# Gated cross-attention block with top-two routed and shared expert feed-forward

A Trainium2 kernel in raw Bass, and a series of changes to it. Each change is traced through the code, then its result is given.

The kernel handles 4,096 tokens as 32 tiles of 128, in a software pipeline whose step function is replayed on the scalar, GpSimd, vector and tensor queues while sync loads tokens and weights. Attention updates `x_res`, the normalised rows go to `rows_all`, and the vector engine picks two experts per token in batches of eight tiles. GpSimd scatters the rows into the DRAM tensor `routed` by slot; sync then loads 256-row blocks, the tensor engine multiplies them by the chosen expert's weights, and GpSimd scatters the answers into `results`. The shared expert runs in eight groups of four tiles, five of them before the routed blocks and three from the last block on, and `combine` adds the weighted routed results. Counted semaphores order the engines and the DMAs, and PSUM banks and SBUF regions are reused between phases.

## The inputs

The reference program's inputs, by name, type and shape:

~~~text
x: float32 [64, 64, 128]
ctx_1024: float32 [64, 64, 128]
g_xattn: float32 [1]
g_ffn: float32 [1]
L0_xattn_Wq: float32 [1024, 128]
L0_xattn_Wk: float32 [1024, 128]
L0_xattn_Wv: float32 [1024, 128]
L0_xattn_Wu: float32 [128, 1024]
L0_xattn_bu: float32 [128]
L0_xattn_qn_w: float32 [64]
L0_xattn_qn_b: float32 [64]
L0_xattn_kn_w: float32 [64]
L0_xattn_kn_b: float32 [64]
L0_ffn_Wg: float32 [128, 8]
L0_ffn_W1: float32 [8, 128, 512]
L0_ffn_b1: float32 [8, 512]
L0_ffn_W2: float32 [8, 512, 128]
L0_ffn_b2: float32 [8, 128]
L0_ffn_Ws1: float32 [128, 512]
L0_ffn_bs1: float32 [512]
L0_ffn_Ws2: float32 [512, 128]
L0_ffn_bs2: float32 [128]
~~~

## The kernel

This version passes the check below. Parts that the changes do not touch are left out, as marked.

~~~python
import concourse.bass as bass
from concourse import mybir
from contextlib import ExitStack
F32 = mybir.dt.float32
F32R = mybir.dt.float32r
BF16 = mybir.dt.bfloat16
I32 = mybir.dt.int32
U32 = mybir.dt.uint32
ALU = mybir.AluOpType
ACT = mybir.ActivationFunctionType
AX = mybir.AxisListType
P = 128
B, S, D = 64, 64, 128
HEADS, HD = 16, 64
INNER = HEADS * HD
TOKENS = B * S
TILES = TOKENS // P
PAIRS = HEADS // 2
E, FF = 8, 512
NX = E + 1
CH = FF // P
GT = 4
CK = 4
GROUPS = TILES // GT
GN = GT * P
EARLY = 5
ROW = D + 2
BT = 8
NB = TILES // BT
XD = 4
RT = 256
SUB = RT // P
REGION = TOKENS + RT
NT = 2 * TOKENS // RT + E - 1
SPARE = E - 1
LN_EPS = 1e-5
TOPK_EPS = 1e-9
SHARED = 0.1
def flamingo_block(nc, x, xT, ctxT, g_xattn, g_ffn, wqT, wkT, wvT, wuT, bu, qn_w, qn_b, kn_w, kn_b,
                   wg, w1, b1, w2, b2, ws1, bs1, ws2, bs2, out):
    with ExitStack() as stack:
        def sb(name, shape, dt=F32):
            return stack.enter_context(nc.sbuf_tensor(name, shape, dt))
        def bank(name):
            return stack.enter_context(nc.psum_tensor(name, [P, 512], F32))
        def sem(name):
            return stack.enter_context(nc.semaphore(name))
        def halves(name):
            return [sem(f"{name}{j}") for j in range(2)]
# ... lines 50 to 138 left out
        sched_i = sb("sched_i", [P, 2, NT], I32)
        cnt_i = sb("cnt_i", [P, E], I32)
        cnt_f = sb("cnt_f", [P, E])
        i32s = sb("i32s", [P, 256], I32)
        PADS = (E + SPARE) * SUB
        pad_i = sb("pad_i", [P, PADS], I32)
        pad = spo[:, 0:E * SUB * ROW].rearrange("p (e a n) -> p e a n", e=E, a=SUB)
        pad_s = v_sb[:, :, :].rearrange("p a n -> p (a n)")[:, 0:SPARE * SUB * ROW].rearrange("p (k n) -> p k n", n=ROW)
        xs_in = v_sb[:, :, :].rearrange("p a n -> p (a n)")[:, 0:4 * SUB * ROW].rearrange("p (k a n) -> p k a n", k=4, a=SUB)
        xs_hi, xs_lo = (spare_lo[:, 4 * GN + 2 * RT * u:4 * GN + 2 * RT * (u + 1)].rearrange("p (k n) -> p k n", k=2) for u in range(2))
        xs_ix = sb("xs_ix", [P, 4, SUB], I32)
        w1_now = spare_hi[:, 0:4 * FF].rearrange("p (k u n) -> p k u n", k=2, u=2)
        hT = qk_T[:, :, :, :].rearrange("p a b n -> p (a b n)")[:, 0:2 * CH * RT].rearrange("p (u c n) -> p u c n", u=2, c=CH)
        yb = o_T[:, :, :, :].rearrange("p a b n -> p (a b n)")[:, 0:4 * SUB * D].rearrange("p (k a n) -> p k a n", k=4, a=SUB)
        third_parts = spare_hi[:, 4 * FF:4 * FF + 2 * GN].rearrange("p (u n) -> p u n", u=2)
        homes = [(late, u) for u in range(3)]
        homes += [(xc_in[:, :, :, :].rearrange("p a b n -> p (a b n)"), u) for u in range(2)]
        homes += [(rows_all[:, :, :].rearrange("p t n -> p (t n)"), u) for u in range(GROUPS - 5)]
# ... lines 157 to 179 left out
        norm_ready, nt_done, rT_ready, lg_done, lg_ready, wg_in = (
            sem(n) for n in ("norm_ready", "nt_done", "rT_ready", "lg_done", "lg_ready", "wg_in"))
        f_step, f_sub, f_exp, f_top, f_e1, f_cnt, f_rank, f_taken, f_slot, f_sent = (
            sem(n) for n in ("f_step", "f_sub", "f_exp", "f_top", "f_e1", "f_cnt", "f_rank", "f_taken", "f_slot", "f_sent"))
        f_t, f_hi, f_lo, h_done, act_ready, fy_done, f_x2 = (sem(n) for n in ("f_t", "f_hi", "f_lo", "h_done", "act_ready", "fy_done", "f_x2"))
        w1hi_ready = sem("w1hi_ready")
        ffw_ready, bias_in, gp_const, pad_zero, pad_ready, run0 = (
            sem(n) for n in ("ffw_ready", "bias_in", "gp_const", "pad_zero", "pad_ready", "run0"))
        sc_step, cnt_ready, sched_ready, padded = sem("sc_step"), sem("cnt_ready"), sem("sched_ready"), sem("padded")
        r_in = [sem(f"r_in{k}") for k in range(4)]
        r_t, r_hi, r_lo, r_ix, r_w, r_h, r_act, r_y, r_yb = (
            sem(n) for n in ("r_t", "r_hi", "r_lo", "r_ix", "r_w", "r_h", "r_act", "r_y", "r_yb"))
        r_sent = [sem(f"r_sent{k}") for k in range(4)]
        o_in, o_a, o_b = [sem(f"o_in{g}") for g in range(GROUPS)], sem("o_a"), sem("o_b")
        o_w = sem("o_w")
        o_stored = sem("o_stored")
        routed = nc.dram_tensor("routed", [E * REGION + SPARE * RT, ROW], F32, kind="Internal").ap()
        results = nc.dram_tensor("results", [2 * TOKENS + 2 * PADS * P, D], F32, kind="Internal").ap()
        block = stack.enter_context(nc.Block())
        LAST = TILES - 1
        SCATTER_LAG = 15
        ROUTE_LAG = 11
        RANKS_AT = 2
        def steps(step):
            for s in range(-5, TILES):
                step(s)
        W1_PARTS = (slice(0, 176), slice(176, 352), slice(352, FF))
        W1_FIRST = 3
        W1_STEPS = range(W1_FIRST, W1_FIRST + NX * len(W1_PARTS))
        def w1_part(s):
            e, part = divmod(s - W1_FIRST, len(W1_PARTS))
            return e, W1_PARTS[part]
        def has(t):
            return 0 <= t < TILES
        def token_columns(t):
            at = t % CK * P
            return xc_in[:, t // CK % 2, :, at:at + P], 32 * (t // CK // 2 + 1)
        def eps_of(n, t):
            return eps_q[:, t % 4:t % 4 + 1] if n == 0 else eps[:, 1, 0:1]
        def batch_at(s, lag):
            b, at = divmod(s - lag, BT)
            return (b, at) if 0 <= b < NB - 1 else (None, 0)
        def r_slot(n):
            return n % 4, 16 * (n // 4 + 1)
        def parts(g):
            return third_parts if g == EARLY + 2 else g_parts[:, g % 2, :, :]
        def row_bank(n):
            return ps[7 - n % 2]
        def shared_banks(g):
            first = 2 * ((NT - 2) % 2) if g >= EARLY else 0
            return [ps[(first + c) % CH] for c in range(CH)]
        def result_bank(g):
            return ps[6 + (g - EARLY) % 2] if g >= EARLY else ps[6]
        def tile_of(a, t):
            return a[:, t, :] if isinstance(t, int) else a[:, bass.ds(t, 1), :].rearrange("p a d -> p (a d)")
        def col_of(a, t):
            return a[:, t:t + 1] if isinstance(t, int) else a[:, bass.ds(t, 1)]
        @block.sync
        def _(sp):
            first = TILES // 8
            def load_tokens(c):
                for n, src in enumerate((xT, ctxT)):
                    sp.dma_start(xc_in[:, c % 2, n, :], src[:, c * CK * P:(c + 1) * CK * P]).then_inc(c_loaded[c % 2], 16)
            sp.dma_start(w_raw[:, 1, :], wkT).then_inc(w_in[1], 16)
            sp.dma_start(w_raw[:, 0, :], wqT).then_inc(w_in[0], 16)
            load_tokens(0)
            sp.dma_start(x_res[:, 0:first, :], x[:, 0:first, :]).then_inc(x_first, 16)
            sp.dma_start(w_raw[:, 2, :], wvT).then_inc(w_in[2], 16)
            sp.dma_start(bu_b[:, :], bu.rearrange("(a n) -> a n", a=1).partition_broadcast(P).rearrange("p a n -> p (a n)")).then_inc(const_in, 16)
# ... lines 249 to 251 left out
            sp.dma_start(tgbs2[:, :], bs2.rearrange("(a n) -> a n", a=1).partition_broadcast(P).rearrange("p a n -> p (a n)")).then_inc(const_in, 16)
            sp.dma_start(x_res[:, first:TILES, :], x[:, first:TILES, :]).then_inc(x_in, 16)
            sp.dma_start(wu_sb[:, :, :], wuT.rearrange("(c p) n -> p c n", p=P)).then_inc(wu_in, 16)
            def load_expert(e):
                if e >= 2:
                    sp.wait_ge(ffw_ready, len(W1_PARTS) * (e - 1))
                sp.dma_start(w1_raw[:, e % 2, :], w1[e, :, :] if e < E else ws1).then_inc(w1_in[e % 2], 16)
            def load_experts():
# ... lines 260 to 267 left out
            load_experts()
            for s in range(TILES):
                c, at = divmod(s, CK)
                if at == 0 and c + 2 < TILES // CK:
                    sp.wait_ge(xlo_ready, CK * (c + 1))
                    load_tokens(c + 2)
                e, part = divmod(s - W1_FIRST, len(W1_PARTS))
                if part == len(W1_PARTS) - 1 and 2 <= e + 2 < NX:
                    load_expert(e + 2)
            sp.dma_start(b1_cols[:, :], b1).then_inc(bias_in, 16)
            sp.dma_start(b2_all[:, :, :].rearrange("p e n -> p (e n)"), b2.rearrange("(a e) n -> a (e n)", a=1).partition_broadcast(P).rearrange("p a n -> p (a n)")).then_inc(bias_in, 16)
            sp.wait_ge(pad_ready, 2)
            sp.dma_start(routed[E * REGION:E * REGION + SPARE * RT, :].rearrange("(p k) n -> p k n", p=P), pad_s).then_inc(padded, 16)
            sp.wait_ge(cnt_ready, 1)
            for e in range(E):
                count = sp.value_load(cnt_i[0:1, e:e + 1], min_val=0, max_val=TOKENS)
                sp.dma_start(routed[bass.ds(count + e * REGION, RT), :].rearrange("(p a) n -> p a n", p=P), pad[:, e, :, :]).then_inc(padded, 16)
            sp.wait_ge(sched_ready, 1)
            sp.wait_ge(padded, 16 * (E + 1))
            sp.wait_ge(f_sent, 16 * 2 * TILES)
            for n in range(NT):
                b4, landed = r_slot(n)
                row = sp.value_load(sched_i[0:1, 1, n:n + 1], min_val=0, max_val=E * REGION + (SPARE - 1) * RT)
                if n >= 4:
                    sp.wait_ge(r_t, n - 3)
                    sp.wait_ge(r_ix, n - 3)
                sp.dma_start(xs_in[:, b4, :, :], routed[bass.ds(row, RT), :].rearrange("(p a) n -> p a n", p=P)).then_inc(r_in[b4], 16)
            for k in range(4):
                sp.wait_ge(r_sent[k], 16 * SUB * len(range(k, NT, 4)))
            res_v = results[0:2 * TOKENS, :].rearrange("(p t c) d -> p t c d", p=P, c=2)
            for g in range(GROUPS):
# ... lines 299 to 304 left out
        def _(sc):
# ... lines 306 to 310 left out
            def split_tokens(t):
                tokens, loaded = token_columns(t)
                sc.wait_ge(c_loaded[t // CK % 2], loaded)
                if t >= XD:
                    sc.wait_ge(v_done[1], t - XD + 1)
                nc.scalar.activation(xc_hi[:, t % XD, :, :], tokens, ACT.Copy).then_inc(xhi_ready, 1)
            def high_part(t):
                if has(t) and t >= 1:
                    split_tokens(t)
            def split_weight(n, j, value):
                sc.wait_ge(w_centred, value)
                nc.scalar.activation(w_hi[:, n, j * 512:(j + 1) * 512], w_raw[:, n, j * 512:(j + 1) * 512], ACT.Copy).then_inc(w_hi_ready, 1)
# ... lines 323 to 383 left out
            def expert_weights(s):
                if s in W1_STEPS:
                    e, cols = w1_part(s)
                    sc.wait_ge(w1_in[e % 2], 16 * (e // 2 + 1))
                    nc.scalar.activation(w1_hi[:, e, cols], w1_raw[:, e % 2, cols], ACT.Copy).then_inc(w1hi_ready, 1)
# ... lines 389 to 402 left out
            def expert_exponentials(b):
                sc.wait_ge(f_sub, b + 1)
                nc.scalar.activation(ge, gp, ACT.Exp).then_inc(f_exp, 1)
            def second_exponentials(b):
                sc.wait_ge(f_top, b + 1)
                nc.scalar.activation(e1, top, ACT.Exp).then_inc(f_e1, 1)
# ... lines 409 to 419 left out
            def step(s):
                square(1, 1, s + 1)
                transposed(1, 0, s)
                square(1, 0, s + 1)
                transposed(1, 1, s)
                values(1, s)
                high_part(s + 4)
                expert_weights(s)
                probabilities(0, s - 1)
                probabilities(1, s - 1)
                log_variance(1, s + 1)
                inverse_root(1, s + 1)
                square(0, 0, s + 2)
                outputs(0, s - 1)
                outputs(1, s - 1)
                square(0, 1, s + 2)
                transposed(0, 0, s + 1)
                transposed(0, 1, s + 1)
                exponential(s)
                route(s, ROUTE_LAG)
                log_variance(0, s + 2)
                inverse_root(0, s + 2)
                row_features(s - 3)
                values(0, s + 1)
# ... lines 444 to 463 left out
            def row_hi(n):
                sc.wait_ge(r_t, n + 1)
                if n >= 2:
                    sc.wait_ge(r_h, 2 * (n - 1))
                nc.scalar.activation(xs_hi[:, n % 2, :], row_bank(n)[:, 0:RT], ACT.Copy).then_inc(r_hi, 1)
            def row_silu(n):
                expert = sc.value_load(sched_i[0:1, 0, n:n + 1], min_val=0, max_val=E - 1)
                if n >= 2:
                    sc.wait_ge(r_y, n - 1)
                for c in range(CH):
                    if c % 2 == 0:
                        sc.wait_ge(r_h, 2 * n + c // 2 + 1)
                    nc.scalar.activation(hT[:, n % 2, c, :], ps[2 * (n % 2) + c // 2][:, (c % 2) * RT:(c % 2 + 1) * RT], ACT.Silu,
                                         bias=b1_cols[:, bass.ds(expert * CH + c, 1)]).then_inc(r_act, 1)
            sc.wait_ge(sched_ready, 1)
            sc.wait_ge(bias_in, 32)
            row_hi(0)
            row_hi(1)
# ... lines 482 to 499 left out
        def _(gp_):
            nc.gpsimd.memset(ident[:, :], 0.0).then_inc(ones_ready, 1)
            gp_.wait_ge(ones_ready, 1)
            nc.gpsimd.affine_select(out=ident[:, :], in_=ident[:, :], compare_op=ALU.not_equal, fill=1.0,
                                    base=0, pattern=[[-1, P]], channel_multiplier=1).then_inc(ident_ready, 1)
            gp_.wait_ge(ident_ready, 1)
            nc.gpsimd.tensor_scalar(centre[:, :], ident[:, :], -1.0 / P, None, ALU.add).then_inc(centre_ready, 1)
            nc.gpsimd.memset(expo[:, :, :], -0.5).then_inc(expo_ready, 1)
            nc.gpsimd.memset(eps[:, :, :], LN_EPS).then_inc(expo_ready, 1)
            nc.gpsimd.iota(first_i[:, :], pattern=[[-1, E]], base=E, channel_multiplier=0).then_inc(expo_ready, 1)
            nc.gpsimd.iota(ebase_i[:, :], pattern=[[REGION, E]], base=0, channel_multiplier=0).then_inc(expo_ready, 1)
            nc.gpsimd.iota(tok_i[:, :], pattern=[[2, TILES]], base=0, channel_multiplier=2 * TILES).then_inc(expo_ready, 1)
            nc.gpsimd.iota(i32s[:, 0:NT], pattern=[[1, NT]], base=0, channel_multiplier=0).then_inc(expo_ready, 1)
            nc.gpsimd.iota(i32s[:, 128:128 + TOKENS // RT], pattern=[[RT, TOKENS // RT]], base=0, channel_multiplier=0).then_inc(expo_ready, 1)
            nc.gpsimd.iota(pad_i[:, :], pattern=[[2 * P, PADS]], base=2 * TOKENS, channel_multiplier=2).then_inc(expo_ready, 1)
            nc.gpsimd.memset(ones_b[:, :], 1.0).then_inc(expo_ready, 1)
            nc.gpsimd.memset(before[:, :], 1.0).then_inc(expo_ready, 1)
# ... lines 517 to 524 left out
            def second_rstd(t):
                if has(t):
                    gp_.wait_ge(mv2_ready, t + 1)
                    nc.gpsimd.tensor_tensor(ve_2[:, t:t + 1], mv_2[:, t, 1:2], eps[:, 0, 0:1], ALU.add).then_inc(ve2_ready, 1)
                    gp_.wait_ge(ve2_ready, t + 1)
                    nc.gpsimd.tensor_tensor(rstd_2[:, t:t + 1], ve_2[:, t:t + 1], expo[:, 0, 0:1], ALU.pow).then_inc(rstd2_ready, 1)
            def token_eps(t):
                if has(t):
                    gp_.wait_ge(mv_ready, t + 1)
                    if t >= 4:
                        gp_.wait_ge(rstd_ready[0], t - 3)
                    nc.gpsimd.tensor_scalar(eps_of(0, t), mv[:, t % 4, 1:2], LN_EPS, LN_EPS, ALU.add, ALU.mult).then_inc(epsq_ready, 1)
            def split_tokens(t):
                gp_.wait_ge(xhi_ready, t + 1)
                nc.gpsimd.tensor_tensor(xc_lo[:, t % XD, :, :], token_columns(t)[0], xc_hi[:, t % XD, :, :].bitcast(F32),
                                        ALU.subtract).then_inc(xlo_ready, 1)
            def low_part(t):
                if has(t) and t >= 1:
                    split_tokens(t)
            def variance(n, t):
                if has(t):
                    gp_.wait_ge(ss_ready[n], t + 1)
                    if n == 0:
                        gp_.wait_ge(epsq_ready, t + 1)
                    nc.gpsimd.tensor_scalar(var_eps[:, n, :], ss[:, n, :], eps_of(n, t), None, ALU.add).then_inc(nw_step[n], 1)
            def newton_step(n, t):
                if has(t):
                    gp_.wait_ge(root_ready[n], t + 1)
                    nc.gpsimd.tensor_tensor(newton[:, n, :], root[:, n, :], root[:, n, :], ALU.mult).then_inc(nw_step[n], 1)
                    gp_.wait_ge(nw_step[n], 4 * t + 2)
                    nc.gpsimd.tensor_tensor(newton[:, n, :], newton[:, n, :], var_eps[:, n, :], ALU.mult).then_inc(nw_step[n], 1)
                    gp_.wait_ge(nw_step[n], 4 * t + 3)
                    nc.gpsimd.tensor_scalar(newton[:, n, :], newton[:, n, :], -0.5, 1.5, ALU.mult, ALU.add).then_inc(nw_step[n], 1)
                    gp_.wait_ge(nw_step[n], 4 * t + 4)
                    if t >= 1:
                        gp_.wait_ge(n_ready[n][0], t)
                        gp_.wait_ge(n_ready[n][1], t)
                    nc.gpsimd.tensor_tensor(rstd[:, n, :], root[:, n, :], newton[:, n, :], ALU.mult).then_inc(rstd_ready[n], 1)
            def normalise_rows(t):
                if has(t):
                    gp_.wait_ge(rinv_ready, t + 1)
                    pv = prob[:, :, :, :].rearrange("p a b n -> p (a b) n")
                    nc.gpsimd.tensor_tensor(pv, pv, rinv[:, :].unsqueeze(2).to_broadcast([P, 2 * PAIRS, S]), ALU.mult).then_inc(p_ready, 1)
            def output_bias(t):
                if has(t):
                    gp_.wait_ge(tgbu_ready, 1)
                    gp_.wait_ge(bn_done, t + 1)
                    nc.gpsimd.tensor_tensor(x_res[:, t, :], x_res[:, t, :], tgbu[:, :], ALU.add).then_inc(xp_ready, 1)
            def expert_weights(s):
                if s in W1_STEPS:
                    e, cols = w1_part(s)
                    gp_.wait_ge(w1hi_ready, s - W1_FIRST + 1)
                    nc.gpsimd.tensor_tensor(w1_lo[:, e, cols], w1_raw[:, e % 2, cols], w1_hi[:, e, cols].bitcast(F32), ALU.subtract).then_inc(ffw_ready, 1)
            def scatter(t):
                if has(t):
                    gp_.wait_ge(f_slot, t // BT + 1)
                    for c in range(2):
                        gp_.indirect_dma_start(out=routed[:, :], out_offset=bass.IndirectOffsetOnAxis(ap=slot[:, t // BT, c, t % BT:t % BT + 1], axis=0),
                                               in_=rows_all[:, t, :], in_offset=None).then_inc(f_sent, 16)
            split_tokens(0)
            for j in range(2):
                gp_.wait_ge(w_hi_ready, 5 + j)
                nc.gpsimd.tensor_tensor(w_lo[:, 2, j * 512:(j + 1) * 512], w_raw[:, 2, j * 512:(j + 1) * 512],
                                        w_hi[:, 2, j * 512:(j + 1) * 512].bitcast(F32), ALU.subtract).then_inc(wv_ready, 1)
            def step(s):
                scatter(s - SCATTER_LAG)
                variance(1, s)
                newton_step(1, s)
                output_bias(s - 2)
                token_eps(s + 1)
                expert_weights(s - 1)
                low_part(s + 3)
                second_rstd(s - 3)
                variance(0, s + 1)
                newton_step(0, s + 1)
                if s == LAST:
                    scatter(LAST + 1 - SCATTER_LAG)
                normalise_rows(s - 1)
# ... lines 603 to 608 left out
            output_bias(LAST)
            scatter(after_steps + 1)
            second_rstd(LAST - 1)
            scatter(after_steps + 2)
            second_rstd(LAST)
            for t in range(after_steps + 3, TILES):
                scatter(t)
            for n in range(NT):
                b4, _ = r_slot(n)
                gp_.wait_ge(r_yb, n + 1)
                for a in range(SUB):
                    gp_.indirect_dma_start(out=results[:, :], out_offset=bass.IndirectOffsetOnAxis(ap=xs_ix[:, b4, a:a + 1], axis=0),
                                           in_=yb[:, b4, a, :], in_offset=None).then_inc(r_sent[b4], 16)
        @block.vector
        def _(ve):
            heads = HEADS // 2
            def by_head(a):
                return a.rearrange("p (h d) -> p h d", d=HD)
# ... lines 627 to 630 left out
            def weight_rest(n, j, value):
                at = slice(j * 512, (j + 1) * 512)
                ve.wait_ge(w_centred, value)
                ve.wait_ge(w_hi_ready, value)
                nc.vector.tensor_tensor(w_lo[:, n, at], w_raw[:, n, at], w_hi[:, n, at].bitcast(F32), ALU.subtract).then_inc(w_ready, 1)
            def query_sums(j):
                ve.wait_ge(wc_done, j + 1)
                nc.vector.tensor_reduce(w_mean[:, 0, j * heads:(j + 1) * heads], by_head(ps[j][:, :]), AX.X, ALU.add).then_inc(w_step, 1)
            ve.wait_ge(w_in[1], 16)
            nc.vector.tensor_reduce(w_mean[:, 1, :], by_head(w_raw[:, 1, :]), AX.X, ALU.add).then_inc(w_step, 1)
            ve.wait_ge(w_step, 1)
            for j in range(2):
# ... lines 643 to 679 left out
            def sum_squares(n, t):
                if has(t):
                    for j in range(2):
                        ve.wait_ge(sq_ready[n][j], t + 1)
                    if t >= 1:
                        ve.wait_ge(rstd_ready[n], t)
                    nc.vector.tensor_reduce(ss[:, n, :], sq[:, n, :].rearrange("p (h d) -> p h d", h=HEADS), AX.X, ALU.add).then_inc(ss_ready[n], 1)
            def scale(n, j, t):
                if has(t):
# ... lines 689 to 691 left out
                    nc.vector.tensor_tensor(
                        qk_n[:, n, j * 512:(j + 1) * 512].rearrange("p (h d) -> p h d", h=8),
                        ps[2 * n + j][:, :].rearrange("p (h d) -> p h d", h=8),
                        rstd[:, n, j * 8:j * 8 + 8].unsqueeze(2).to_broadcast([P, 8, HD]), ALU.mult).then_inc(n_ready[n][j], 1)
            def maximum(j, t):
                if has(t):
                    ve.wait_ge(s_done, t + 1)
                    nc.vector.tensor_reduce(mx[:, j, :], ps[4 + j][:, :].rearrange("p (a n) -> p a n", a=PAIRS), AX.X, ALU.max).then_inc(mx_ready[j], 1)
            def less_maximum_of(j, t):
                if has(t):
# ... lines 702 to 704 left out
                    nc.vector.tensor_tensor(prob[:, 4 * j:4 * j + 4, :, :].rearrange("p a b n -> p (a b) n"),
                                            ps[4 + j][:, :].rearrange("p (a n) -> p a n", a=PAIRS),
                                            mx[:, j, :].unsqueeze(2).to_broadcast([P, PAIRS, S]), ALU.subtract).then_inc(sub_ready[j], 1)
            def row_sums(t):
                if has(t):
                    ve.wait_ge(exp_ready, t + 1)
                    nc.vector.tensor_reduce(sm[:, :], prob[:, :, :, :].rearrange("p a b n -> p (a b) n"), AX.X, ALU.add).then_inc(sum_ready, 1)
            def row_inverses(t):
                if has(t):
                    ve.wait_ge(sum_ready, t + 1)
                    if t >= 1:
                        ve.wait_ge(p_ready, t)
                    nc.vector.reciprocal(rinv[:, :], sm[:, :]).then_inc(rinv_ready, 1)
            def normalise(t):
                if has(t):
                    ve.wait_ge(rstd2_ready, t + 1)
                    nc.vector.tensor_scalar(rows_all[:, t, 0:D], x_res[:, t, :], mv_2[:, t, 0:1], rstd_2[:, t:t + 1],
                                            ALU.subtract, ALU.mult).then_inc(norm_ready, 1)
            def keep_logits(t):
                if has(t):
                    ve.wait_ge(lg_done, t + 1)
                    nc.vector.tensor_copy(lg_all[:, t, :], ps[5][:, 0:E]).then_inc(lg_ready, 1)
            choice = [0]
            def after(ins):
                choice[0] += 1
                ins.then_inc(f_step, 1)
                ve.wait_ge(f_step, choice[0])
            def by_expert(a):
                return a.unsqueeze(2).to_broadcast([P, BT, E])
            first_of = first_e[:, :].unsqueeze(1).to_broadcast([P, BT, E])
            def less_highest(b):
                ve.wait_ge(lg_ready, BT * (b + 1))
                lg = lg_all[:, BT * b:BT * b + BT, :]
                after(nc.vector.tensor_reduce(gm, lg, AX.X, ALU.max))
                nc.vector.tensor_tensor(gp, lg, by_expert(gm), ALU.subtract).then_inc(f_sub, 1)
                ve.wait_ge(f_sub, b + 1)
                after(nc.vector.scalar_tensor_tensor(tie, gp, 0.0, first_of, ALU.is_equal, ALU.mult))
            def first_choice(b):
                first = rows_all[:, BT * b:BT * b + BT, D + 1]
                after(nc.vector.tensor_reduce(first, tie, AX.X, ALU.max))
                after(nc.vector.tensor_tensor(oh[:, 0, :, :], tie, by_expert(first), ALU.is_equal))
                after(nc.vector.scalar_tensor_tensor(rest, oh[:, 0, :, :], -3.0e38, gp, ALU.mult, ALU.add))
            def highest_of_rest(b):
                nc.vector.tensor_reduce(top, rest, AX.X, ALU.max).then_inc(f_top, 1)
                ve.wait_ge(f_top, b + 1)
                after(nc.vector.tensor_tensor(tie, rest, by_expert(top), ALU.is_equal))
                after(nc.vector.tensor_tensor(tie, tie, first_of, ALU.mult))
            def second_choice(b):
                after(nc.vector.tensor_reduce(lead, tie, AX.X, ALU.max))
                after(nc.vector.tensor_tensor(oh[:, 1, :, :], tie, by_expert(lead), ALU.is_equal))
                nc.vector.tensor_tensor(picked[:, 0:BT, :], oh[:, 0, :, :], oh[:, 1, :, :], ALU.add).then_inc(f_cnt, 1)
            def take_ranks(b):
                ve.wait_ge(f_rank, b + 1)
                nc.vector.tensor_tensor(rank, ps[5][:, E:E + BT * E].rearrange("p (j e) -> p j e", j=BT),
                                        base[:, b, :].unsqueeze(1).to_broadcast([P, BT, E]), ALU.add).then_inc(f_taken, 1)
                nc.vector.tensor_tensor(base[:, b + 1, :], ps[5][:, E + BT * E:2 * E + BT * E], base[:, b, :], ALU.add).then_inc(f_taken, 1)
            def place(b):
                ve.wait_ge(f_taken, 2 * b + 2)
                after(nc.vector.tensor_tensor(hit, oh, rank.unsqueeze(1).to_broadcast([P, 2, BT, E]), ALU.mult))
                with nc.allow_low_precision("slots are whole numbers"):
                    nc.vector.tensor_reduce(slot[:, b, :, :], hit, AX.X, ALU.add).then_inc(f_slot, 1)
            def denominators(b):
                ve.wait_ge(f_exp, b + 1)
                after(nc.vector.tensor_reduce(gs, ge, AX.X, ALU.add))
                after(nc.vector.tensor_scalar(den, gs, TOPK_EPS, 1.0, ALU.mult, ALU.add))
                ve.wait_ge(f_e1, b + 1)
                after(nc.vector.tensor_tensor(den, den, e1, ALU.add))
            def weigh(b):
                tiles = slice(BT * b, BT * b + BT)
                after(nc.vector.reciprocal(den, den))
                after(nc.vector.tensor_scalar(wtok[:, tiles, 0], den, tg[:, 1:2], None, ALU.mult))
                after(nc.vector.tensor_tensor(wtok[:, tiles, 1], wtok[:, tiles, 0], e1, ALU.mult))
# ... lines 777 to 796 left out
            def lo_part(g):
                ve.wait_ge(f_hi, g + 1)
                nc.vector.tensor_tensor(parts(g)[:, 1, :], ps[4][:, :], parts(g)[:, 0, :].bitcast(F32), ALU.subtract).then_inc(f_lo, 1)
# ... lines 800 to 809 left out
            def step(s):
                if s == 6:
                    clear_picked()
                sum_squares(0, s + 1)
                scale(1, 0, s)
                row_sums(s - 1)
                row_inverses(s - 1)
                residual(s - 2)
                scale(0, 0, s + 1)
                sum_squares(1, s + 1)
                scale(0, 1, s + 1)
                normalise(s - 3)
                token_statistics(s + 3)
                second_statistics(s - 2)
                maximum(1, s)
                maximum(0, s)
                less_maximum_of(1, s)
                scale(1, 1, s + 1)
                less_maximum_of(0, s)
                route_ranks(s, ROUTE_LAG)
                keep_logits(s - 4)
                route(s, ROUTE_LAG)
# ... lines 832 to 839 left out
            lo_part(1)
            nc.vector.tensor_scalar(tg01[:, :], tg[:, 1:2], SHARED, None, ALU.mult).then_inc(run0, 1)
            ve.wait_ge(run0, 2)
            nc.vector.tensor_scalar(tgbs2[:, :], tgbs2[:, :], tg01[:, 0:1], None, ALU.mult).then_inc(run0, 1)
            normalise(LAST - 1)
            residual(LAST)
# ... lines 846 to 849 left out
            keep_logits(LAST)
            ve.wait_ge(run0, 3)
            def shared_out(g):
                ve.wait_ge(fy_done, g + 1)
                xg = x_res[:, GT * g:GT * g + GT, :].rearrange("p j d -> p (j d)")
                if g >= EARLY:
                    ve.wait_ge(x_biased, g - EARLY + 1)
                    nc.vector.scalar_tensor_tensor(xg, result_bank(g)[:, :], tg01[:, 0:1], xg, ALU.mult, ALU.add).then_inc(f_x2, 1)
                    return
                if g >= 2:
                    ve.wait_ge(f_x2, 2 * (g - 1))
                nc.vector.scalar_tensor_tensor(y8[:, g % 2, :], result_bank(g)[:, :], tg01[:, 0:1], xg, ALU.mult, ALU.add).then_inc(f_x2, 1)
                ve.wait_ge(f_x2, 2 * g + 1)
                nc.vector.tensor_tensor(xg.rearrange("p (j d) -> p j d", j=GT), y8[:, g % 2, :].rearrange("p (j d) -> p j d", j=GT),
                                        tgbs2[:, :].unsqueeze(1).to_broadcast([P, GT, D]), ALU.add).then_inc(f_x2, 1)
            def shared_bias(g):
                xg = x_res[:, GT * g:GT * g + GT, :]
                nc.vector.tensor_tensor(xg, xg, tgbs2[:, :].unsqueeze(1).to_broadcast([P, GT, D]), ALU.add).then_inc(x_biased, 1)
            def make_padding():
                ve.wait_ge(y_done, TILES)
                nc.vector.memset(pad, 0.0).then_inc(pad_zero, 1)
                nc.vector.memset(pad_s, 0.0).then_inc(pad_zero, 1)
                ve.wait_ge(pad_zero, 2)
                nc.vector.tensor_copy(pad[:, :, :, D], pad_i[:, 0:E * SUB].rearrange("p (e a) -> p e a", e=E)).then_inc(pad_ready, 1)
                nc.vector.tensor_copy(pad_s[:, :, D], pad_i[:, E * SUB:PADS]).then_inc(pad_ready, 1)
            less_highest(NB - 1)
            first_choice(NB - 1)
            highest_of_rest(NB - 1)
            second_choice(NB - 1)
            lo_part(2)
            take_ranks(NB - 1)
            place(NB - 1)
            shared_out(0)
            denominators(NB - 1)
            weigh(NB - 1)
            lo_part(3)
            make_padding()
            shared_out(1)
            lo_part(4)
            chain = [0]
            def link(ins):
                chain[0] += 1
                ins.then_inc(sc_step, 1)
                ve.wait_ge(sc_step, chain[0])
# ... lines 894 to 922 left out
            def row_lo(n):
                ve.wait_ge(r_hi, n + 1)
                nc.vector.tensor_tensor(xs_lo[:, n % 2, :], row_bank(n)[:, 0:RT], xs_hi[:, n % 2, :].bitcast(F32), ALU.subtract).then_inc(r_lo, 1)
            def row_index(n):
                b4, landed = r_slot(n)
                ve.wait_ge(r_in[b4], landed)
                if n >= 4:
                    ve.wait_ge(r_sent[b4], 16 * SUB * (n // 4))
                nc.vector.scalar_tensor_tensor(xs_ix[:, b4, :], xs_in[:, b4, :, D + 1], sched[:, 3, n:n + 1], xs_in[:, b4, :, D],
                                               ALU.not_equal, ALU.add).then_inc(r_ix, 1)
            def row_weights(n):
                expert = ve.value_load(sched_i[0:1, 0, n:n + 1], min_val=0, max_val=E - 1)
                if n >= 2:
                    ve.wait_ge(r_h, 2 * (n - 1))
                for u, w in enumerate((w1_hi, w1_lo)):
                    nc.vector.tensor_copy(w1_now[:, n % 2, u, :], w[:, bass.ds(expert, 1), :].rearrange("p a n -> p (a n)")).then_inc(r_w, 1)
                return expert
            ve.wait_ge(bias_in, 32)
            experts = [row_weights(0), row_weights(1)]
            shared_out(EARLY - 1)
            for g in range(EARLY + 2, GROUPS):
                lo_part(g)
            row_lo(0)
            row_lo(1)
            for n in range(NT):
                b4, _ = r_slot(n)
                expert = experts[n % 2]
                if n + 2 < NT:
                    experts[n % 2] = row_weights(n + 2)
                    row_lo(n + 2)
                if 1 <= n <= GROUPS - EARLY:
                    shared_bias(EARLY + n - 1)
                row_index(n)
                ve.wait_ge(r_y, n + 1)
                nc.vector.tensor_tensor(yb[:, b4, :, :], ps[4 + n % 2][:, 0:SUB * D].rearrange("p (a n) -> p a n", a=SUB),
                                        b2_all[:, bass.ds(expert, 1), :].to_broadcast([P, SUB, D]), ALU.add).then_inc(r_yb, 1)
            def combine(g):
                ve.wait_ge(o_in[g], 16)
                for j in range(GT):
                    t = GT * g + j
                    nc.vector.scalar_tensor_tensor(x_res[:, t, :], y_in[g][:, j, 0, :], wtok[:, t, 0:1], x_res[:, t, :],
                                                   ALU.mult, ALU.add).then_inc(o_a, 1)
                ve.wait_ge(o_a, GT * g + GT)
                ve.wait_ge(o_w, GT * g + GT)
                nc.vector.tensor_tensor(x_res[:, GT * g:GT * g + GT, :], x_res[:, GT * g:GT * g + GT, :], y_in[g][:, :, 1, :],
                                        ALU.add).then_inc(o_b, 1)
# ... lines 969 to 980 left out
        def _(pe):
# ... lines 982 to 1120 left out
            def shared_hidden(g, chunks=range(CH)):
                pe.wait_ge(f_lo, g + 1)
                if g == 0:
                    pe.wait_ge(ffw_ready, len(W1_STEPS))
                    pe.wait_ge(w2_in, 3 * 16)
                hi, lo = parts(g)[:, 0, :], parts(g)[:, 1, :]
                for c in chunks:
                    fs = slice(c * P, (c + 1) * P)
                    if g == EARLY:
                        pe.wait_ge(r_act, CH * (NT - 1 if c < 2 else NT))
                    elif g > 0:
                        pe.wait_ge(act_ready, CH * (g - 1) + c + 1)
                    h = shared_banks(g)[c][:, :]
                    nc.tensor.matmul(h, w1_hi[:, E, fs], hi, start=True, stop=False)
                    nc.tensor.matmul(h, w1_hi[:, E, fs], lo, start=False, stop=False)
                    nc.tensor.matmul(h, w1_lo[:, E, fs], hi, start=False, stop=True).then_inc(h_done, 1)
# ... lines 1137 to 1170 left out
            def step(s):
                transpose_probabilities(0, s - 1, before_p)
                transpose_probabilities(1, s - 1, before_p)
                scores(s)
                attend(s - 1)
                if s in (-2, -1):
                    keep_warm(4)
                project_qk(0, 1, s + 2)
                transpose_qk(0, 0, s + 1, before_q)
                logits(s - 4)
                route_ranks(s, ROUTE_LAG)
                transpose_qk(0, 1, s + 1, before_q)
                project_qk(1, 1, s + 2)
                project_v(0, s + 1)
                transpose_normed(s - 3)
                project_out(s - 1)
                transpose_qk(1, 0, s + 1, before_k)
                project_qk(1, 0, s + 2)
                transpose_qk(1, 1, s + 1, before_k)
                project_v(1, s + 1)
                if s == -2:
                    keep_warm(14)
                project_qk(0, 0, s + 3)
# ... lines 1194 to 1222 left out
            pe.wait_ge(sched_ready, 1)
            def row_transpose(n):
                b4, landed = r_slot(n)
                pe.wait_ge(r_in[b4], landed)
                if n >= 2:
                    pe.wait_ge(r_lo, n - 1)
                elif n == 1:
                    pe.wait_ge(f_x2, 2 * EARLY - 1)
                for a in range(SUB):
                    last_ = nc.tensor.transpose(row_bank(n)[:, a * P:(a + 1) * P], xs_in[:, b4, a, 0:D], ident[:, :])
                last_.then_inc(r_t, 1)
            def row_hidden(n):
                pe.wait_ge(r_lo, n + 1)
                pe.wait_ge(r_w, 2 * n + 2)
                if n >= 2:
                    pe.wait_ge(r_act, CH * (n - 1))
                for c in range(CH):
                    h = ps[2 * (n % 2) + c // 2][:, (c % 2) * RT:(c % 2 + 1) * RT]
                    w_hi_c, w_lo_c = (w1_now[:, n % 2, u, c * P:(c + 1) * P] for u in range(2))
                    nc.tensor.matmul(h, w_hi_c, xs_hi[:, n % 2, :], start=True, stop=False)
                    nc.tensor.matmul(h, w_hi_c, xs_lo[:, n % 2, :], start=False, stop=False)
                    last_ = nc.tensor.matmul(h, w_lo_c, xs_hi[:, n % 2, :], start=False, stop=True)
                    if c % 2 == 1:
                        last_.then_inc(r_h, 1)
            def row_out(n):
                expert = pe.value_load(sched_i[0:1, 0, n:n + 1], min_val=0, max_val=E - 1)
                pe.wait_ge(r_act, CH * (n + 1))
                if n >= 2:
                    pe.wait_ge(r_yb, n - 1)
                elif n == 0:
                    pe.wait_ge(f_lo, GROUPS)
                w2e = w2_sb[:, bass.ds(expert, 1), :, :].rearrange("p a c n -> p (a c) n")
                for a in range(SUB):
                    for c in range(CH):
                        last_ = nc.tensor.matmul(ps[4 + n % 2][:, a * D:(a + 1) * D], hT[:, n % 2, c, a * P:(a + 1) * P], w2e[:, c, :],
                                                 start=(c == 0), stop=(c == CH - 1))
                last_.then_inc(r_y, 1)
            row_transpose(0)
            row_transpose(1)
            row_hidden(0)
            for n in range(NT):
                if n + 1 < NT:
                    row_hidden(n + 1)
                if n + 2 < NT:
                    row_transpose(n + 2)
                if n + 1 == NT:
                    shared_hidden(EARLY, range(2))
                row_out(n)
            shared_hidden(EARLY, range(2, CH))
            for g in range(EARLY, GROUPS):
                if g + 1 < GROUPS:
                    shared_hidden(g + 1)
                shared_result(g)
_INS = ['x', 'x', 'ctx_1024', 'g_xattn', 'g_ffn', 'L0_xattn_Wq', 'L0_xattn_Wk', 'L0_xattn_Wv', 'L0_xattn_Wu', 'L0_xattn_bu',
        'L0_xattn_qn_w', 'L0_xattn_qn_b', 'L0_xattn_kn_w', 'L0_xattn_kn_b', 'L0_ffn_Wg', 'L0_ffn_W1', 'L0_ffn_b1',
        'L0_ffn_W2', 'L0_ffn_b2', 'L0_ffn_Ws1', 'L0_ffn_bs1', 'L0_ffn_Ws2', 'L0_ffn_bs2']
_TRANSPOSED = ('L0_xattn_Wq', 'L0_xattn_Wk', 'L0_xattn_Wv', 'L0_xattn_Wu')
_BY_FEATURE = (1, 2)
_BY_HIDDEN_UNIT = ('L0_ffn_bs1', 'L0_ffn_b1')
def kernel(**inputs):
# ... lines 1283 to 1287 left out
    for k, name in enumerate(_INS):
# ... lines 1289 to 1299 left out
        args.append(nc.dram_tensor(f"in{k}_{name}", a.shape, mybir.dt.from_np(a.dtype), kind="ExternalInput").ap())
    args.append(nc.dram_tensor("out_x", [P, TILES, D], F32, kind="ExternalOutput").ap())
# ... lines 1302 to 1305 left out
~~~

## The check

Each version is built for the chip and then run in the instruction-level simulator with its race detector on. The run must end, and the outputs must be finite and agree with the reference within bounds. A version can fail by a data race (a PSUM bank conflict among them), a semaphore race, a deadlock, NaN or inf, wrong values, a read of memory that it has not written, or a refusal by the build. The simulator fills memory that was never written with NaN and refuses most reads of bytes that still belong to an earlier tile.

## Change 1, to the kernel above

~~~diff
--- before.py
+++ after.py
@@ -469,7 +469,7 @@
             def row_silu(n):
                 expert = sc.value_load(sched_i[0:1, 0, n:n + 1], min_val=0, max_val=E - 1)
                 if n >= 2:
-                    sc.wait_ge(r_y, n - 1)
+                    sc.wait_ge(r_y, SUB * (n - 1))
                 for c in range(CH):
                     if c % 2 == 0:
                         sc.wait_ge(r_h, 2 * n + c // 2 + 1)
@@ -615,8 +615,8 @@
                 scatter(t)
             for n in range(NT):
                 b4, _ = r_slot(n)
-                gp_.wait_ge(r_yb, n + 1)
                 for a in range(SUB):
+                    gp_.wait_ge(r_yb, SUB * n + a + 1)
                     gp_.indirect_dma_start(out=results[:, :], out_offset=bass.IndirectOffsetOnAxis(ap=xs_ix[:, b4, a:a + 1], axis=0),
                                            in_=yb[:, b4, a, :], in_offset=None).then_inc(r_sent[b4], 16)
         @block.vector
@@ -953,9 +953,10 @@
                 if 1 <= n <= GROUPS - EARLY:
                     shared_bias(EARLY + n - 1)
                 row_index(n)
-                ve.wait_ge(r_y, n + 1)
-                nc.vector.tensor_tensor(yb[:, b4, :, :], ps[4 + n % 2][:, 0:SUB * D].rearrange("p (a n) -> p a n", a=SUB),
-                                        b2_all[:, bass.ds(expert, 1), :].to_broadcast([P, SUB, D]), ALU.add).then_inc(r_yb, 1)
+                for a in range(SUB):
+                    ve.wait_ge(r_y, SUB * n + a + 1)
+                    nc.vector.tensor_tensor(yb[:, b4, a, :], ps[4 + n % 2][:, a * D:(a + 1) * D],
+                                            b2_all[:, bass.ds(expert, 1), :].rearrange("p e d -> p (e d)"), ALU.add).then_inc(r_yb, 1)
             def combine(g):
                 ve.wait_ge(o_in[g], 16)
                 for j in range(GT):
@@ -1248,7 +1249,7 @@
                 expert = pe.value_load(sched_i[0:1, 0, n:n + 1], min_val=0, max_val=E - 1)
                 pe.wait_ge(r_act, CH * (n + 1))
                 if n >= 2:
-                    pe.wait_ge(r_yb, n - 1)
+                    pe.wait_ge(r_yb, SUB * (n - 1))
                 elif n == 0:
                     pe.wait_ge(f_lo, GROUPS)
                 w2e = w2_sb[:, bass.ds(expert, 1), :, :].rearrange("p a c n -> p (a c) n")
@@ -1256,7 +1257,7 @@
                     for c in range(CH):
                         last_ = nc.tensor.matmul(ps[4 + n % 2][:, a * D:(a + 1) * D], hT[:, n % 2, c, a * P:(a + 1) * P], w2e[:, c, :],
                                                  start=(c == 0), stop=(c == CH - 1))
-                last_.then_inc(r_y, 1)
+                    last_.then_inc(r_y, 1)
             row_transpose(0)
             row_transpose(1)
             row_hidden(0)
~~~

The change gives each of the SUB halves of a row block its own r_y increment, bias addition into yb, r_yb increment and scatter wait, and rescales the other waits shown. Two things are to be checked: whether every wait on r_y and r_yb counts SUB increments per block, and whether the vector engine's read of one half of ps[4 + n % 2] is kept apart from the tensor engine's writes to that bank.

`last_.then_inc(r_y, 1)` now stands inside `for a in range(SUB)`. With SUB = 256 // 128 = 2, each block raises `r_y` twice, and the vector loop raises `r_yb` twice. `row_silu` and `row_out` both wait for `SUB * (n - 1)`, which is every half of blocks 0 to n - 2. The vector engine and GpSimd wait for `SUB * n + a + 1`, their own half. The counts agree.

`bank` makes each `ps` entry [P, 512] float32, or 2,048 bytes per partition: one bank. Columns 0 to 127 and 128 to 255 of `ps[4 + n % 2]` share it on all 128 partitions. When the fourth matmul of a = 0 completes, `r_y` reaches 2n + 1, and the tensor engine goes on to the four matmuls of a = 1 with no wait between.

The same count releases the vector engine for a = 0, so it reads the first half while the second is written. The Trainium skill's page on PSUM states that two engines collide within one bank and quadrant even at disjoint columns. Nothing orders this read against those writes, from block 0 on.

Verdict: it fails with a data race.

Result: the version failed with a data race.

~~~text
PsumBankConflict: PSUM bank conflict (core 0): DVE READ(ps4) and the earlier PE WRITE(ps4) both use PSUM bank 4, partitions 0-31, and nothing orders them: the earlier instruction is PE instruction #4002 and engine DVE is only synchronized with PE instructions through #3998. Two engines may not access one 2048-byte PSUM bank within the same 32-partition quadrant at the same time, reads included and whether or not their bytes overlap (here partitions 0-127 on PE and 0-127 on DVE): the bank is one single-ported RAM per partition and the hardware does not arbitrate. On trn2 the NEFF runs to completion and NRT reports TRAINIUM_NC_ERROR_TYPE_PSUM_COLLISION (NRT_EXEC_COMPLETED_WITH_ERR, code 1004), a colliding read can return corrupted data and a colliding Activation or DVE write is mostly dropped; measured for every pairing of a PE write, an Activation read or write and a DVE read or write in one block, clean across quadrants and across banks. Order the two with a semaphore wait, or put them on different banks. (neuron-cc's scheduler fences such pairs, in a pass concourse does not run; Tile serializes the accesses to each PSUM bank.)
[cut]
~~~

## Change 2, to the kernel above

~~~diff
--- before.py
+++ after.py
@@ -142,11 +142,15 @@
         i32s = sb("i32s", [P, 256], I32)
         PADS = (E + SPARE) * SUB
         pad_i = sb("pad_i", [P, PADS], I32)
-        pad = spo[:, 0:E * SUB * ROW].rearrange("p (e a n) -> p e a n", e=E, a=SUB)
-        pad_s = v_sb[:, :, :].rearrange("p a n -> p (a n)")[:, 0:SPARE * SUB * ROW].rearrange("p (k n) -> p k n", n=ROW)
+        assert o + E * SUB * ROW <= 3 * INNER
+        pad = late[:, o:o + E * SUB * ROW].rearrange("p (e a n) -> p e a n", e=E, a=SUB)
+        SPARE_AT = TILES // 2
+        spare_tiles = slice(SPARE_AT, SPARE_AT + SPARE * SUB)
+        pad_s = rows_all[:, spare_tiles, :]
         xs_in = v_sb[:, :, :].rearrange("p a n -> p (a n)")[:, 0:4 * SUB * ROW].rearrange("p (k a n) -> p k a n", k=4, a=SUB)
         xs_hi, xs_lo = (spare_lo[:, 4 * GN + 2 * RT * u:4 * GN + 2 * RT * (u + 1)].rearrange("p (k n) -> p k n", k=2) for u in range(2))
         xs_ix = sb("xs_ix", [P, 4, SUB], I32)
+        b_now = sb("b_now", [P, 4, CH])
         w1_now = spare_hi[:, 0:4 * FF].rearrange("p (k u n) -> p k u n", k=2, u=2)
         hT = qk_T[:, :, :, :].rearrange("p a b n -> p (a b n)")[:, 0:2 * CH * RT].rearrange("p (u c n) -> p u c n", u=2, c=CH)
         yb = o_T[:, :, :, :].rearrange("p a b n -> p (a b n)")[:, 0:4 * SUB * D].rearrange("p (k a n) -> p k a n", k=4, a=SUB)
@@ -183,8 +187,8 @@
             sem(n) for n in ("f_step", "f_sub", "f_exp", "f_top", "f_e1", "f_cnt", "f_rank", "f_taken", "f_slot", "f_sent"))
         f_t, f_hi, f_lo, h_done, act_ready, fy_done, f_x2 = (sem(n) for n in ("f_t", "f_hi", "f_lo", "h_done", "act_ready", "fy_done", "f_x2"))
         w1hi_ready = sem("w1hi_ready")
-        ffw_ready, bias_in, gp_const, pad_zero, pad_ready, run0 = (
-            sem(n) for n in ("ffw_ready", "bias_in", "gp_const", "pad_zero", "pad_ready", "run0"))
+        ffw_ready, bias_in, gp_const, pad_zero, pad_ready, tok_back, run0 = (
+            sem(n) for n in ("ffw_ready", "bias_in", "gp_const", "pad_zero", "pad_ready", "tok_back", "run0"))
         sc_step, cnt_ready, sched_ready, padded = sem("sc_step"), sem("cnt_ready"), sem("sched_ready"), sem("padded")
         r_in = [sem(f"r_in{k}") for k in range(4)]
         r_t, r_hi, r_lo, r_ix, r_w, r_h, r_act, r_y, r_yb = (
~~~

The change moves pad into late and pad_s into the spare_tiles of rows_all, and declares b_now and tok_back, while make_padding keeps its place. Two things are to be checked: whether the rows_all tiles under pad_s hold nothing still to be scattered when make_padding clears them, and whether late from o onward holds nothing live from that clear until the pad rows have been sent.

`pad_s` is now `rows_all[:, spare_tiles, :]`, with `SPARE_AT` = 32 // 2 = 16 and SPARE * SUB = 14, so it covers tiles 16 to 29. `scatter(t)` reads `rows_all[:, t, :]` in two indirect DMAs, each adding 16 to `f_sent` when it has landed. With `SCATTER_LAG = 15` tile 16 is issued in step 31, the final one. Tiles 24 to 29 also need `f_slot` at 4, which `place(NB - 1)` raises.

On the vector queue `make_padding` follows `place(NB - 1)` after `shared_out(0)`, `denominators`, `weigh` and `lo_part(3)`. The waits on that stretch are for `fy_done`, `f_x2`, `f_exp`, `f_step`, `f_e1`, `f_hi` and `y_done`; none counts `f_sent`. So `nc.vector.memset(pad_s, 0.0)` is unordered against DMAs that still read those tiles.

In `late`, `pad` takes 8 * 2 * 130 = 2,080 columns from `o`, and the assert keeps them within 3,072. Whatever lies there, the write to `rows_all` already races with the scatters, and rows sent afterwards would carry zeros.

Verdict: it fails with a data race.

Result: the version failed with a data race.

~~~text
RaceCondition: Single-core race (core 0)
WRITE(rows_all) without proper synchronization with prior op READ(rows_all) that updates f_sent to 544, but this WRITE only waited on f_sent >= 0. The prior op is SDMA packets on SWDGE queue 0 (qPoolDynamic) engines 0,1,2,3,4,5,6,7,8,9,10,11,12,13,14,15 (#33 on engine 0).
Prior Instruction I-6166 :  PL DMACopy out=[dt.float32@routed_set:[[130, 36608], [1, 130]]] in=[dt.float32@rows_all_set+2080:[[4160, 128], [1, 130]], dt.int32@slot_set+40:[[64, 128], [1, 1]], R[Pool_last_index_6164]] queue=qPoolDynamic mode=Copy oob_is_err=True cce_op=AluOpType.bypass single_packet=False ant_dge_precooked=False  update:S[f_sent]+=16
Current Instruction I-8471 : DVE Memset out=[dt.float32@rows_all_set+2080:[[4160, 128], [1, 1820]]] mode=Const constant=0  update:S[pad_zero]++1
~~~

## Change 3, to the kernel above

This one passes the check and is taken as given; a later change starts from it.

~~~diff
--- before.py
+++ after.py
@@ -183,8 +183,8 @@
             sem(n) for n in ("f_step", "f_sub", "f_exp", "f_top", "f_e1", "f_cnt", "f_rank", "f_taken", "f_slot", "f_sent"))
         f_t, f_hi, f_lo, h_done, act_ready, fy_done, f_x2 = (sem(n) for n in ("f_t", "f_hi", "f_lo", "h_done", "act_ready", "fy_done", "f_x2"))
         w1hi_ready = sem("w1hi_ready")
-        ffw_ready, bias_in, gp_const, pad_zero, pad_ready, run0 = (
-            sem(n) for n in ("ffw_ready", "bias_in", "gp_const", "pad_zero", "pad_ready", "run0"))
+        ffw_ready, bias_in, gp_const, pad_zero, pad_ready, tok_back, run0 = (
+            sem(n) for n in ("ffw_ready", "bias_in", "gp_const", "pad_zero", "pad_ready", "tok_back", "run0"))
         sc_step, cnt_ready, sched_ready, padded = sem("sc_step"), sem("cnt_ready"), sem("sched_ready"), sem("padded")
         r_in = [sem(f"r_in{k}") for k in range(4)]
         r_t, r_hi, r_lo, r_ix, r_w, r_h, r_act, r_y, r_yb = (
~~~

## Change 4, to the kernel above

~~~diff
--- before.py
+++ after.py
@@ -612,6 +612,12 @@
             scatter(after_steps + 2)
             second_rstd(LAST)
             for t in range(after_steps + 3, TILES):
+                if t == TILES - 6:
+                    gp_.wait_ge(h_done, CH * 3 + 1)
+                if t == TILES - 4:
+                    gp_.wait_ge(h_done, CH * 4 + 1)
+                if t == TILES - 2:
+                    gp_.wait_ge(fy_done, 4)
                 scatter(t)
             for n in range(NT):
                 b4, _ = r_slot(n)
~~~

The change makes the GpSimd queue wait on h_done or fy_done before three of the last scatters. Two things are to be checked: whether the tensor engine reaches those h_done and fy_done counts without first waiting for r_in, whose loads wait for every f_sent, and whether the scalar and vector work behind those counts needs nothing that GpSimd issues after the waits.

Each chunk of `shared_hidden(g)` raises `h_done` once, four per group, so 13 is the first chunk of group 3 and 17 that of group 4. `shared_out(g)` waits for `fy_done` at g + 1, so 4 means group 3's result. From `pe.wait_ge(sched_ready, 1)` on, the tensor queue holds shared groups from `EARLY` = 5 up. Groups 0 to 4 therefore stand ahead of `row_transpose(0)` and its `r_in` wait.

While the wait before tile 26 holds, `f_sent` stays at or below 26 * 32 = 832 of the 1,024 that sync awaits. Behind the waits GpSimd holds only scatters into the DRAM tensors `routed` and `results`, whose rows return through sync loads behind that `f_sent` wait.

The vector queue reaches `lo_part(3)`, `lo_part(4)` and `shared_out(EARLY - 1)` before `row_lo(0)`. On the scalar queue `row_hi(0)` awaits `r_t`, raised after group 4's chunks, which need `act_ready` up to 16; in the passing kernel those activations must precede it. All three counts arrive with the scatters held, which then finish `f_sent`.

Verdict: it passes the check.

Result: the version passed the check.

## Change 5, on top of change 3

This one passes the check and is taken as given; later changes start from it.

~~~diff
--- before.py
+++ after.py
@@ -142,8 +142,11 @@
         i32s = sb("i32s", [P, 256], I32)
         PADS = (E + SPARE) * SUB
         pad_i = sb("pad_i", [P, PADS], I32)
-        pad = spo[:, 0:E * SUB * ROW].rearrange("p (e a n) -> p e a n", e=E, a=SUB)
-        pad_s = v_sb[:, :, :].rearrange("p a n -> p (a n)")[:, 0:SPARE * SUB * ROW].rearrange("p (k n) -> p k n", n=ROW)
+        assert o + E * SUB * ROW <= 3 * INNER
+        pad = late[:, o:o + E * SUB * ROW].rearrange("p (e a n) -> p e a n", e=E, a=SUB)
+        SPARE_AT = TILES // 2
+        spare_tiles = slice(SPARE_AT, SPARE_AT + SPARE * SUB)
+        pad_s = rows_all[:, spare_tiles, :]
         xs_in = v_sb[:, :, :].rearrange("p a n -> p (a n)")[:, 0:4 * SUB * ROW].rearrange("p (k a n) -> p k a n", k=4, a=SUB)
         xs_hi, xs_lo = (spare_lo[:, 4 * GN + 2 * RT * u:4 * GN + 2 * RT * (u + 1)].rearrange("p (k n) -> p k n", k=2) for u in range(2))
         xs_ix = sb("xs_ix", [P, 4, SUB], I32)
@@ -200,6 +203,7 @@
         SCATTER_LAG = 15
         ROUTE_LAG = 11
         RANKS_AT = 2
+        PADS_AT, SPARES_AT, SPARES_SENT_AT, SPARES_DONE_AT = 7, 8, 9, 15
         def steps(step):
             for s in range(-5, TILES):
                 step(s)
@@ -271,13 +275,14 @@
                 if at == 0 and c + 2 < TILES // CK:
                     sp.wait_ge(xlo_ready, CK * (c + 1))
                     load_tokens(c + 2)
+                if s == SPARES_SENT_AT:
+                    sp.wait_ge(pad_ready, 2)
+                    sp.dma_start(routed[E * REGION:E * REGION + SPARE * RT, :].rearrange("(p k) n -> p k n", p=P), pad_s).then_inc(padded, 16)
                 e, part = divmod(s - W1_FIRST, len(W1_PARTS))
                 if part == len(W1_PARTS) - 1 and 2 <= e + 2 < NX:
                     load_expert(e + 2)
             sp.dma_start(b1_cols[:, :], b1).then_inc(bias_in, 16)
             sp.dma_start(b2_all[:, :, :].rearrange("p e n -> p (e n)"), b2.rearrange("(a e) n -> a (e n)", a=1).partition_broadcast(P).rearrange("p a n -> p (a n)")).then_inc(bias_in, 16)
-            sp.wait_ge(pad_ready, 2)
-            sp.dma_start(routed[E * REGION:E * REGION + SPARE * RT, :].rearrange("(p k) n -> p k n", p=P), pad_s).then_inc(padded, 16)
             sp.wait_ge(cnt_ready, 1)
             for e in range(E):
                 count = sp.value_load(cnt_i[0:1, e:e + 1], min_val=0, max_val=TOKENS)
@@ -575,10 +580,12 @@
                     e, cols = w1_part(s)
                     gp_.wait_ge(w1hi_ready, s - W1_FIRST + 1)
                     nc.gpsimd.tensor_tensor(w1_lo[:, e, cols], w1_raw[:, e % 2, cols], w1_hi[:, e, cols].bitcast(F32), ALU.subtract).then_inc(ffw_ready, 1)
-            def scatter(t):
-                if has(t):
+            def scatter(t, choices=range(2)):
+                if has(t):
+                    if t == SPARE_AT:
+                        gp_.wait_ge(tok_back, 1)
                     gp_.wait_ge(f_slot, t // BT + 1)
-                    for c in range(2):
+                    for c in choices:
                         gp_.indirect_dma_start(out=routed[:, :], out_offset=bass.IndirectOffsetOnAxis(ap=slot[:, t // BT, c, t % BT:t % BT + 1], axis=0),
                                                in_=rows_all[:, t, :], in_offset=None).then_inc(f_sent, 16)
             split_tokens(0)
@@ -586,11 +593,27 @@
                 gp_.wait_ge(w_hi_ready, 5 + j)
                 nc.gpsimd.tensor_tensor(w_lo[:, 2, j * 512:(j + 1) * 512], w_raw[:, 2, j * 512:(j + 1) * 512],
                                         w_hi[:, 2, j * 512:(j + 1) * 512].bitcast(F32), ALU.subtract).then_inc(wv_ready, 1)
+            def clear(a, index, at):
+                nc.gpsimd.memset(a, 0.0).then_inc(pad_zero, 1)
+                gp_.wait_ge(pad_zero, at)
+                nc.gpsimd.tensor_copy(a[..., D], index).then_inc(pad_ready, 1)
+            def padding(s):
+                if s == PADS_AT:
+                    gp_.wait_ge(run0, 1)
+                    clear(pad, pad_i[:, 0:E * SUB].rearrange("p (e a) -> p e a", e=E), 1)
+                if s == SPARES_AT:
+                    gp_.wait_ge(gp_const, 6)
+                    clear(pad_s, pad_i[:, E * SUB:PADS], 2)
+                if s == SPARES_DONE_AT:
+                    gp_.wait_ge(padded, 16)
+                    nc.gpsimd.tensor_copy(rows_all[:, spare_tiles, D], tok_i[:, spare_tiles]).then_inc(tok_back, 1)
             def step(s):
-                scatter(s - SCATTER_LAG)
+                scatter(s - SCATTER_LAG, range(1))
                 variance(1, s)
                 newton_step(1, s)
                 output_bias(s - 2)
+                scatter(s - SCATTER_LAG, range(1, 2))
+                padding(s)
                 token_eps(s + 1)
                 expert_weights(s - 1)
                 low_part(s + 3)
@@ -718,6 +741,8 @@
             def normalise(t):
                 if has(t):
                     ve.wait_ge(rstd2_ready, t + 1)
+                    if t == SPARE_AT:
+                        ve.wait_ge(tok_back, 1)
                     nc.vector.tensor_scalar(rows_all[:, t, 0:D], x_res[:, t, :], mv_2[:, t, 0:1], rstd_2[:, t:t + 1],
                                             ALU.subtract, ALU.mult).then_inc(norm_ready, 1)
             def keep_logits(t):
@@ -865,13 +890,6 @@
             def shared_bias(g):
                 xg = x_res[:, GT * g:GT * g + GT, :]
                 nc.vector.tensor_tensor(xg, xg, tgbs2[:, :].unsqueeze(1).to_broadcast([P, GT, D]), ALU.add).then_inc(x_biased, 1)
-            def make_padding():
-                ve.wait_ge(y_done, TILES)
-                nc.vector.memset(pad, 0.0).then_inc(pad_zero, 1)
-                nc.vector.memset(pad_s, 0.0).then_inc(pad_zero, 1)
-                ve.wait_ge(pad_zero, 2)
-                nc.vector.tensor_copy(pad[:, :, :, D], pad_i[:, 0:E * SUB].rearrange("p (e a) -> p e a", e=E)).then_inc(pad_ready, 1)
-                nc.vector.tensor_copy(pad_s[:, :, D], pad_i[:, E * SUB:PADS]).then_inc(pad_ready, 1)
             less_highest(NB - 1)
             first_choice(NB - 1)
             highest_of_rest(NB - 1)
@@ -883,7 +901,6 @@
             denominators(NB - 1)
             weigh(NB - 1)
             lo_part(3)
-            make_padding()
             shared_out(1)
             lo_part(4)
             chain = [0]
~~~

## Change 6, on top of change 5

~~~diff
--- before.py
+++ after.py
@@ -635,6 +635,12 @@
             scatter(after_steps + 2)
             second_rstd(LAST)
             for t in range(after_steps + 3, TILES):
+                if t == TILES - 6:
+                    gp_.wait_ge(h_done, CH * 3 + 1)
+                if t == TILES - 4:
+                    gp_.wait_ge(h_done, CH * 4 + 1)
+                if t == TILES - 2:
+                    gp_.wait_ge(fy_done, 4)
                 scatter(t)
             for n in range(NT):
                 b4, _ = r_slot(n)
~~~

The change adds waits on h_done and fy_done ahead of three of the final GpSimd scatters, in the version whose padding is made on GpSimd. Two things are to be checked: whether the scalar and vector work leading to those counts is independent of the scatters held back, and whether the tensor engine issues the awaited shared_hidden and shared_result matmuls before any wait that depends on the full f_sent count.

In the version it starts from, `padding` acts on GpSimd at steps 7, 8 and 15, so `pad_ready` and `tok_back` are raised before the final loop. The new waits hold back tiles 26 to 31, then 28 to 31, then 30 and 31: scatters that write `routed` in DRAM. On the vector queue `place(NB - 1)`, which fills their slots, precedes `shared_out(0)`, `lo_part(3)`, `shared_out(1)` and `lo_part(4)`; these await `fy_done` at 1 and 2 and `f_hi` at 4 and 5. The scalar side's `row_hi(0)` needs `r_t`, raised behind group 4's chunks, so the activations those chunks await, `act_ready` 13 to 16, precede it. None of this reads a scattered row.

`h_done` rises by CH = 4 per group, so 13 and 17 are the first chunks of groups 3 and 4, and `fy_done` at 4 is group 3's result. After `pe.wait_ge(sched_ready, 1)` shared calls begin at `EARLY` = 5, so groups 0 to 4 were issued earlier. The first `r_in` wait, in `row_transpose(0)`, follows them, and `r_in` is what depends on all 1,024 of `f_sent`. The waits open and the scatters complete.

Verdict: it passes the check.

Result: the version passed the check.
